# A change to a kernel

A Trainium2 kernel in Tile. Each change is traced through the code before it is run; then its result is given, and at the end why.

## The inputs

From the reference program:

~~~python
kernel_name = 'mk_gnn_resnorm_d1_gnn_r8_7450f4'
_drawn_inputs = setup_inputs
def setup_inputs(seed: int=0):
    np.random.seed(seed)
    _w = jnp.asarray
    def _rec_inputs():
        import jax
        import jax.numpy as jnp
        _gk = jax.random.key(seed)
        x = -0.0002117 + 1 * jax.random.normal(jax.random.fold_in(_gk, 1), (12500, 256), jnp.float32)
        src = jax.random.randint(jax.random.fold_in(_gk, 2), (200000,), 0, 12500, jnp.int32)
        dst = jnp.minimum((12500 * jax.random.uniform(jax.random.fold_in(_gk, 3), (200000,)) ** 2.0).astype(jnp.int32), 99999)
        _o = jnp.argsort(dst, stable=True)
        src = src[_o]
        dst = dst[_o]
        return (x, src, dst)
    x, src, dst = _rec_inputs()
    def _L0_gnn_setup():
        import jax, jax.numpy as jnp
        import numpy as np
        N_NODES = 12500
        N_EDGES = 200000
        D_FEAT = 256
        HIDDEN = 256
        OUT = 256
        def _glorot(key, shape):
            fan_in, fan_out = shape
            lim = np.sqrt(6.0 / (fan_in + fan_out))
            return jax.random.uniform(key, shape, jnp.float32, -lim, lim)
        def _sage_conv(x, src, dst, W_l, b_l, W_r):
            msgs = x[src]
            agg = jax.ops.segment_sum(msgs, dst, num_segments=N_NODES)
            deg = jax.ops.segment_sum(jnp.ones((src.shape[0],), x.dtype), dst, num_segments=N_NODES)
            mean = agg / jnp.maximum(deg, 1.0)[:, None]
            return mean @ W_l + b_l + x @ W_r
        key = jax.random.key(seed)
        ks = jax.random.split(key, 8)
        x = jax.random.normal(ks[0], (N_NODES, D_FEAT), jnp.float32)
        edge_index = jax.random.randint(ks[1], (2, N_EDGES), 0, N_NODES, jnp.int64)
        return {'x': x, 'edge_index': edge_index, 'W1_l': _glorot(ks[2], (D_FEAT, HIDDEN)), 'b1': jnp.zeros((HIDDEN,), jnp.float32), 'W1_r': _glorot(ks[3], (D_FEAT, HIDDEN)), 'W2_l': _glorot(ks[4], (HIDDEN, HIDDEN)), 'b2': jnp.zeros((HIDDEN,), jnp.float32), 'W2_r': _glorot(ks[5], (HIDDEN, HIDDEN)), 'W3': _glorot(ks[6], (HIDDEN, OUT)), 'b3': jnp.zeros((OUT,), jnp.float32)}
    _L0_gnn_all = _L0_gnn_setup()
    _L0_gnn_in = {k: v for k, v in _L0_gnn_all.items() if k in ('W1_l', 'b1', 'W1_r', 'W2_l', 'b2', 'W2_r', 'W3', 'b3')}
    del _L0_gnn_all
    return {'x': x, 'src': src, 'dst': dst, 'L0_gnn_W1_l': _L0_gnn_in['W1_l'], 'L0_gnn_b1': _L0_gnn_in['b1'], 'L0_gnn_W1_r': _L0_gnn_in['W1_r'], 'L0_gnn_W2_l': _L0_gnn_in['W2_l'], 'L0_gnn_b2': _L0_gnn_in['b2'], 'L0_gnn_W2_r': _L0_gnn_in['W2_r'], 'L0_gnn_W3': _L0_gnn_in['W3'], 'L0_gnn_b3': _L0_gnn_in['b3']}
def setup_inputs(seed=0):
    import zlib
    import numpy as np
    out = dict(_drawn_inputs(seed))
    spreads = {'L0_gnn_b1': (0.0, 0.1), 'L0_gnn_b2': (0.0, 0.1), 'L0_gnn_b3': (0.0, 0.1)}
    factors = {}
    for name, (base, spread) in spreads.items():
        noise = np.random.default_rng([zlib.crc32(name.encode()), seed]).standard_normal(out[name].shape)
        drawn = base * np.exp(spread * noise) if base else spread * noise
        out[name] = jnp.asarray(drawn.astype(out[name].dtype))
    for name, factor in factors.items():
        out[name] = (out[name] * factor).astype(out[name].dtype)
    return out
~~~

## The kernel

This version passes the check below. Parts that the changes do not touch are left out, as marked.

~~~python
from contextlib import ExitStack
from itertools import chain, islice
import concourse.bass as bass
import concourse.tile as tile
from concourse import mybir
from concourse._compat import with_exitstack
F32 = mybir.dt.float32
F32R = mybir.dt.float32r
F16 = mybir.dt.float16
BF16 = mybir.dt.bfloat16
I32 = mybir.dt.int32
U16 = mybir.dt.uint16
U8 = mybir.dt.uint8
AF = mybir.ActivationFunctionType
OP = mybir.AluOpType
PSUM = bass.MemoryType.PSUM
DRAM = bass.MemoryType.DRAM
DVE = mybir.EngineType.DVE
ACT = mybir.EngineType.Activation
PE = mybir.EngineType.PE
POOL = mybir.EngineType.Pool
IN_ORDER = mybir.DependencyInfo(mybir.DependencyClass.NoSync, mybir.DependencyReason.DATA)
LANDED = mybir.DependencyInfo(mybir.DependencyClass.Sync, mybir.DependencyReason.DATA)
P = 128
LN_EPS = 1e-5
def kernel_body(tc, x, src, dst, w1l, b1, w1r, w2l, b2, w2r, w3, b3, out):
    args = (x, src, dst, w1l, b1, w1r, w2l, b2, w2r, w3, b3, out)
    with tc.tile_pool(name="flag", bufs=1) as pool:
        flag = pool.tile([1, 1], I32, name="flag")
        by_runs(tc, *args, flag)
        unfit = tc.nc.values_load(
            flag[0:1, 0:1], min_val=0, max_val=1,
            skip_runtime_bounds_check_because="it is clamped to 0..1 where it is made")
    with tc.If(unfit > 0):
        by_sorting(tc, *args)
@with_exitstack
def by_runs(
    ctx: ExitStack,
    tc: tile.TileContext,
    x: bass.AP,
    src: bass.AP,
    dst: bass.AP,
    w1l: bass.AP,
    b1: bass.AP,
    w1r: bass.AP,
    w2l: bass.AP,
    b2: bass.AP,
    w2r: bass.AP,
    w3: bass.AP,
    b3: bass.AP,
    out: bass.AP,
    flag: bass.AP,
):
    nc = tc.nc
    N, D = x.shape
    E = src.shape[0]
    NB = -(-N // P)
    NC = D // P
    NP = NB // 2
    G, W = 4, 32
    NT = -(-E // P)
    NG = -(-NT // G)
    CH = -(-NT // P)
    FAR = 1 << 20
    SLACKS = [(0, 7), (NT - 64, 4), (NT - 16, 2), (NT - 6, 1)]
    RB = 8
    RN = RB * P
    assert D % P == 0 and E % 2 == 0 and G * W == P and NB % 2 == 0
    def slack(t):
        return [by for since, by in SLACKS if since <= t][-1]
    def at_least(t):
        return N * (max(t - slack(t), 0) / NT) ** 2 - 2
    def at_most(t):
# ... lines 74 to 80 stand in the diff
    lows = [before_node(n0, G) for n0, _ in COUNTED]
    highs = [min(t for t in range(0, NT, G) if at_least(t) >= n1) for _, n1 in COUNTED]
    FROM1, FROM2 = before_node(HOT1, 2 * G), before_node(HOT2, 2 * G)
    NONE1, NONE2 = before_node(HOT1, G), before_node(HOT2, G)
    HT = highs[-1]
    HC = -(-HT // P)
    FIRST = P
    ROOMS = [5, 5, 7, 7] + [5] * 5 + [7] * 5 + [9] * 5 + [10] * 4
    WIDEST = max(ROOMS)
    assert HT <= 32 * len(ROOMS) and lows[1] >= FIRST
    def room(t):
        return ROOMS[t // 32]
    C0 = FROM1 // P
    MIXED2 = (FROM2, FROM2 + -(-(highs[-1] - FROM2) // (2 * G)) * 2 * G)
    PAIRS = 9 * P
    groups = [(t, 2) for t in range(FROM1, PAIRS, 2 * G)] + [(t, 1) for t in range(PAIRS, NT, G)]
    n_pairs = (PAIRS - FROM1) // (2 * G)
    first2 = groups.index((FROM2, 2))
    assert MIXED2[1] <= PAIRS
    LAST, SOON = 2, 4 * G
    LATE0 = (NB - LAST) * P
    assert FROM2 + SOON <= MIXED2[1] and groups[first2 + 1] == (FROM2 + 2 * G, 2)
    last_h, missed = {}, {}
    consts = ctx.enter_context(tc.tile_pool(name="consts", bufs=1))
    dram = ctx.enter_context(tc.tile_pool(name="dram", bufs=1, space=DRAM))
    h_d = dram.tile([NB * P, D], F32, name="h_d")
    x2_d = dram.tile([P, NB, 2, D], F32, name="x2_d")
    h2_d = dram.tile([P, NB, 2, D], F32, name="h2_d")
    xw_d = dram.tile([P, NB, D], F32, name="xw_d")
    CW = DN + WIDEST
    count_d = [dram.tile([P, NP, CW], U16, name=f"count{g}_d") for g in (1, 2, 3)]
    counted_only = ExitStack()
    ctx.enter_context(counted_only)
    count_tables = counted_only.enter_context(tc.tile_pool(name="count_tables", bufs=1, side="right"))
    src_t = consts.tile([P, (CH - C0) * P], I32, name="src_t")
    lo_t = consts.tile([P, (CH - C0) * P], BF16, name="lo_t")
    lo_t2 = consts.tile([P, MIXED2[1] - MIXED2[0]], BF16, name="lo_t2")
    lo2 = consts.tile([P, len(groups)], F32, name="lo2")
    low_t = count_tables.tile([P, HT], BF16, name="low_t")
    spans = [(lows[g] // P, -(-highs[g] // P)) for g in range(NCG)]
    tiles_of = [highs[g] - lows[g] for g in range(NCG)]
    after_from = [max(t, FIRST - G) for t in lows]
    def by_group(widths, dtype, name):
        t = count_tables.tile([P, sum(widths)], dtype, name=name)
        return t, [t[:, sum(widths[:i]):sum(widths[:i + 1])] for i in range(len(widths))]
    tables, key_t = by_group(tiles_of, F32, "tables")
    unit_t = count_tables.tile([P, HT], F32, name="unit_t")
    unit_b = count_tables.tile([P, HT], BF16, name="unit_b")
    _, after_t = by_group([highs[g] - after_from[g] for g in range(NCG)], BF16, "afters")
    assert all(t % G == 0 for t in (*lows, *highs, *after_from))
    ident = consts.tile([P, P], F32, name="ident")
    LW = 130
    lanes_5 = consts.tile([P, 5, LW // 5 + 2], F16, name="lanes_5")
    lanes_4 = count_tables.tile([P, P, G], BF16, name="lanes_4")
    assert NP % 7 == 0
    lane_b = consts.tile([P, P], BF16, name="lane_b")
    SW = max(WIDEST * NP, P + WIDEST, DN)
    steps = count_tables.tile([P, SW], F16, name="steps")
    assert WIDEST * NP <= DN
    ones = consts.tile([P, 1], F32, name="ones")
    zeros_b = consts.tile([P, P], BF16, name="zeros_b")
    hist = consts.tile([P, HC, WIDEST], BF16, name="hist")
    start = consts.tile([P, HC], F32, name="start")
    TESTS = 16
    bad = consts.tile([P, TESTS], F32, name="bad")
    nc.vector.memset(bad, 0.0)
    n_tests = 0
    def test(p=P, p0=0):
        nonlocal n_tests
        n_tests += 1
        assert n_tests <= TESTS
        return bad[p0:p0 + p, n_tests - 1:n_tests]
    early = ctx.enter_context(tc.tile_pool(name="early", bufs=1))
    chosen_pool = ctx.enter_context(tc.tile_pool(name="chosen", bufs=1))
    NGOT = 4
    DW = D + 4
    got = [early.tile([P, G, DW], F32, name=f"got{i}") for i in range(NGOT)]
    X0 = DW - D
    sums = early.tile([P, NC, RN + P], F32, name="sums")
    spare = early.tile([P, RN + P], F32, name="spare")
    degs = spare[0:1]
    lists = early.tile([P, max(len(groups), sum(tiles_of[N1:]))], I32, name="lists")
    place = lists[0:1, :len(groups)]
    offs, at = [], 0
    for g, n in enumerate(tiles_of):
        if g == N1:
            at = 0
        offs.append(spare[32:33, at:at + n].bitcast(I32) if g < N1 else lists[32:33, at:at + n])
        at += n
    assert sum(tiles_of[:N1]) <= RN + P
# ... lines 171 to 208 left out
    class Gathers:
        def __init__(self, table, second):
            self.table, self.second = table, second
            self.width = D if second else D + 1
            self.hot = HOT2 if second else HOT1
# ... lines 214 to 296 left out
    HELD = [counts[1], counts[0], counts[1], counts[0], counts[0]]
    SHARE = 0.3
# ... lines 299 to 303 left out
    work = ctx.enter_context(tc.tile_pool(name="work", bufs=2))
# ... lines 305 to 318 left out
    def layer(gathers, block, n_pieces, dense, room_for, left, late=iter(())):
        queue, waiting, done = [], [], set()
# ... lines 321 to 333 left out
        def begin():
# ... lines 335 to 337 left out
            if waiting and waiting[0][0] not in AHEAD_OF:
                return
            if waiting:
                b, *of = waiting.pop(0)
# ... lines 342 to 369 left out
        def summed(before):
# ... lines 371 to 375 left out
            while begun < left_after(before[0]):
                upto[begun] = len(adds)
                if begun >= early:
                    waiting.append((begun,))
                    early = begun + 1
                begun += 1
        filler = dense(waiting)
# ... lines 383 to 399 left out
        for i in range(i0, n - left):
            before = gathers.step()
            spend(ROUND)
            for part in range(3):
                if part == 2 and before:
                    summed(before)
                if part < 2:
                    pieces(part)
                fill(room_for * (part + 1) / 3, part == 0)
# ... lines 409 to 430 left out
        while queue or waiting:
# ... lines 432 to 447 left out
    def loaded(b, back, table):
# ... lines 449 to 451 left out
        if table is h2_d:
            tc.add_manual_dep(load.ins, rows_after, LANDED, reason="the first layer's last gathers")
        return rows
    AHEAD_OF = set()
    def splitting():
        bufs = 5
        order = [*range(HOT1 // P, NB, 2), *range(0, HOT1 // P, 2)]
        assert NB % 2 == 0 and (HOT1 // P) % 2 == 0
# ... lines 460 to 473 left out
        def multiplied(i, v, x_t):
# ... lines 475 to 488 left out
            nc.sync.dma_start(x2_d[:, b:b + 2], s)
# ... lines 490 to 502 left out
    def held(i):
        def of(b):
            return each[i][:, b // 2, :DN, b % 2]
        return of
# ... lines 507 to 518 left out
    def products(n0, counts_of, table, into):
# ... lines 520 to 541 left out
        for i, t in enumerate(into):
# ... lines 543 to 546 left out
    def count(g, to):
        lo_g = lows[g]
# ... lines 549 to 577 left out
        before = None
        for t in range(lo_g, highs[g]):
# ... lines 580 to 591 left out
            nc.tensor.matmul(ps[:, :w * NP], lhsT=s, rhs=r[:, :w * NP], start=j == 0 and alone,
                             stop=j == n_in - 1, skip_group_check=not alone)
            of = ps[:, :w * NP].rearrange("p (d s) -> p s d", s=NP)
            if t < FIRST:
                if j == n_in - 1:
                    into = near[:, :, bass.ds(off_near.at(t - j), w)]
                    nc.vector.tensor_tensor(into, into, of, op=OP.add)
            else:
                copies.append(nc.scalar.copy(to[:, :, bass.ds(off_act.at(t), w)], of).ins)
                if len(copies) > 1:
                    tc.add_manual_dep(copies[-1], copies[-2].name, IN_ORDER, reason="later nodes' counts come last")
            yield count_cost(t)
            before = s, aft
            if t == FIRST - 1:
                seen = work.tile([P, NP // 7], F32, name="seen", bufs=1)
                for b in range(0, NP, 7):
                    nc.scalar.copy(to[:, b:b + 7, :NEAR], near[:, b:b + 7, :NEAR])
                    nc.vector.tensor_reduce(seen[:, b // 7:b // 7 + 1], each[1][:, b:b + 7, :NEAR],
                                            axis=mybir.AxisListType.XYZ, op=OP.add)
                    yield 0.0, 1.6, 1.4
                seen_ps = count_pool.tile([P, 512], F32, name="count_ps")
                nc.tensor.matmul(seen_ps[0:1, :NP // 7], lhsT=ones, rhs=seen, start=True, stop=True)
                n_seen = work.tile([1, 1], F32, name="n_seen", bufs=1)
                nc.vector.tensor_reduce(n_seen, seen_ps[0:1, :NP // 7], axis=mybir.AxisListType.X, op=OP.add)
                nc.vector.tensor_scalar(test(1), n_seen, float(FIRST * P), None, op0=OP.not_equal)
                yield COST_REST
    def degrees(blocks):
        ps = beside_pool.tile([P, DN], F32, name="beside_ps")
        for b in range(blocks):
            n0 = b * P
            chunks = [c for c in range(HC) if at_most((c + 1) * P) + WIDEST > n0 and at_least(c * P) <= n0 + P]
            for c in chunks:
                begins = work.tile([P, P + WIDEST], BF16, name="begins")
                nc.vector.tensor_scalar(begins, steps[:, :P + WIDEST], start[:, c:c + 1], float(WIDEST - n0),
                                        op0=OP.subtract, op1=OP.is_equal)
                for k in range(WIDEST):
                    nc.tensor.matmul(ps[:, b:b + 1], lhsT=begins[:, WIDEST - k:WIDEST - k + P],
                                     rhs=hist[:, c, k:k + 1], start=c == chunks[0] and k == 0,
                                     stop=c == chunks[-1] and k == WIDEST - 1)
                yield COST_DEGREES
        deg = work.tile([P, blocks], F32, name="d_deg", bufs=1)
        nc.vector.tensor_scalar(deg, ps[:, :blocks], 1.0, None, op0=OP.max)
        nc.vector.reciprocal(rdeg[:, :blocks], deg)
    COST_DEGREES, COST_REST, COST_SPLIT = (0.5, 0.25, 0.0), (0.0, 0.0, 0.3), (0.95, 1.25, 0.7)
    COST_TURN, COST_AHEAD = (0.5, 0.0, 0.37), (0.95, 0.0, 0.0)
    COST_PRODUCT = (1.0, 0.0, 0.62)
    def count_cost(t):
        n = room(t) * NP
        on_dve = 0.40 + 0.00026 * n
        if t < FIRST:
            return n / 2350, on_dve + (0.5 if t % G == G - 1 else 0.0), 0.0
        return n / 2350 + 0.06, on_dve + 0.1, 0.24 + 0.00094 * n
    def mixed(*parts):
        left = [[what, whole, 0.0] for what, whole in parts]
        while left:
            p = min(left, key=lambda p: p[2] / p[1])
            cost = next(p[0], None)
            if cost is None:
                left.remove(p)
            else:
                p[2] += max(cost)
                yield cost
    def moved(out, in_):
        for b0 in range(0, NP, 7):
            nc.sync.dma_start(out[:, b0:b0 + 7], in_[:, b0:b0 + 7])
            yield COST_REST
    def dense(waiting, made):
        ready = []
        for p in made:
            if isinstance(p[0], float):
                yield p
            else:
                ready.append(p)
        waiting.extend(ready)
    def counting(*gs):
        def one_by_one():
            for g in gs:
                yield from count(g, HELD[g])
        return one_by_one(), sum(max(count_cost(t)) for g in gs for t in range(lows[g], highs[g]))
    def moving(out, in_):
# ... lines 672 to 678 stand in the diff
        soon_src = work.tile([P, SOON], I32, name="soon_src", tag="d_deg", bufs=1)
        soon_key = work.tile([P, SOON], F32, name="soon_key", tag="begins")
        soon_far = work.tile([P, SOON], F32, name="soon_far", tag="begins")
        e = FROM2 - C0 * P
        nc.vector.tensor_copy(soon_key, src_t[:, e:e + SOON])
        nc.vector.tensor_scalar(soon_src, soon_key, float(LATE0 - 1), None, op0=OP.min)
        nc.vector.tensor_scalar(soon_key, soon_key, -float(LATE0), None, op0=OP.add)
        nc.vector.tensor_scalar(soon_far, soon_key, 0.0, 1000.0, op0=OP.is_ge, op1=OP.mult)
        nc.vector.tensor_tensor(soon_lo, soon_far, lo_t2[:, :SOON], op=OP.add)
        yield COST_REST
        ps = [count_pool.tile([P, 512], F32, name="count_ps") for _ in range(LAST)]
        live = range(NONE2, FROM2 + SOON)
        for t in live[::2]:
            c = t - FROM2
            from_last = work.tile([P, 2, LAST * P], BF16, name="from_last", tag="low")
            for k in range(2):
                nc.vector.tensor_scalar(from_last[:, k], steps[:, :LAST * P], soon_key[:, c + k:c + k + 1], None,
                                        op0=OP.is_equal)
            to = work.tile([P, 2, W], BF16, name="to", tag="aft")
            nc.vector.tensor_tensor(to, lo_t2[:, c:c + 2].unsqueeze(2).to_broadcast([P, 2, W]),
                                    lane_b[:, :W].unsqueeze(1).to_broadcast([P, 2, W]), op=OP.is_equal)
            for k in range(2):
                for i in range(LAST):
                    at = (t + k - live.start) * W
                    nc.tensor.matmul(ps[i][:, at:at + W], lhsT=from_last[:, k, i * P:(i + 1) * P], rhs=to[:, k],
                                     start=True, stop=True)
            yield 0.3, 0.9, 0.0
        for i in range(LAST):
            part = work.tile([P, len(live), W], BF16, name="missed", tag="x_sb")
            nc.scalar.copy(part, ps[i][:, :len(live) * W].rearrange("p (t w) -> p t w", w=W))
            missed[i] = part
        yield 0.0, 0.0, 0.9
    def stages_1(waiting):
        nonlocal rows_pool, wide_pool
        nc.vector.memset(counts[0][:, :, DN:], 0.0)
        pair_cost = max(COST_SPLIT) + max(COST_AHEAD) + 2 * max(COST_TURN)
        yield [counting(3), (chain(testing(), degrees(HOT1 // P)), 42.0 + 12.0),
               (splitter, (NB // 2 - n_split / 4) * pair_cost)]
        split_only.close()
        rows_pool = layer_1.enter_context(tc.tile_pool(name="rows_1", bufs=1))
        wide_pool = rows_pool
        into = [rows_pool.tile([P, NC, 256], F32, name=f"sums_{i}", bufs=1) for i in range(2)]
        nc.vector.memset(counts[1][:, :, DN:], 0.0)
        counted_2, cost_2 = counting(2)
        yield [passed(waiting, 1536, held(0), x2_d, into), (chain(late_rows(), counted_2), cost_2 + 7.0),
# ... lines 724 to 732 stand in the diff
        yield [passed(waiting, 2048, held(0), h2_d, into)]
        for g in range(1, 4):
            yield [passed(waiting, COUNTED[g][0], streamed(count_d[g - 1]), h2_d, into)]
    def staged(stages):
        def run(waiting):
            for parts in stages(waiting):
                yield from mixed(*parts)
        return run
    def load_rows(table, n_rows, b, name, tag=None, pool=None):
        t = (pool or work).tile([P, D], F32, name=name, tag=tag or name)
        n = min(P, n_rows - b * P)
        if n < P:
            nc.vector.memset(t, 0.0)
        nc.sync.dma_start(t[:n], table[b * P:b * P + n, :])
        return t
    def transposed(t, ps, name, tag=None, relu=False):
        for c in range(NC):
            nc.tensor.transpose(ps[:, c], t[:, c * P:(c + 1) * P], ident)
        s = work.tile([P, NC, P], F32, name=name, tag=tag or name)
        nc.scalar.activation(s, ps[:, :NC], AF.Relu if relu else AF.Copy)
        return s
    def ring(b):
        r = (b % RB) * P
        return sums[:, :, r:r + P], degs[:, r:r + P]
    def overlap(b, with_deg):
        if b % RB == 0:
            s, d = ring(b)
            nc.vector.tensor_add(s, s, sums[:, :, RN:])
            nc.scalar.copy(sums[:, :, RN:], zeros)
            if with_deg:
                nc.vector.tensor_add(d, d, degs[:, RN:])
                nc.scalar.copy(degs[:, RN:], zeros[0:1, 0])
    def settled(op, since):
        for add in adds[since:]:
            tc.declare_no_dep(op.ins, add, reason="these sums are of later blocks")
        tc.add_manual_dep(op.ins, adds[since - 1].name, LANDED, reason="the block's sums")
    def sage(b, agg, since, wl, own):
        ps = block_bank()
        for c in range(NC):
            product = nc.tensor.matmul(ps[:, 0], lhsT=agg[:, c], rhs=wl[:, c], start=c == 0,
                                       stop=c == NC - 1)
            if since:
                settled(product, since)
        if since:
            settled(nc.scalar.copy(agg, zeros), since)
        given.add(b)
        nc.vector.scalar_tensor_tensor(own, ps[:, 0], rdeg[:, b:b + 1], own, op0=OP.mult, op1=OP.add)
        return own
    def block_bank():
        if block_pool is None:
            t = mixed_pool.tile([P, 4, P], F32, name="block_ps", tag="mixed")
        else:
            t = block_pool.tile([P, 4, P], F32, name="block_ps")
        return t.rearrange("p (two a) l -> p two (a l)", two=2)
    def turned():
        t = block_bank()
        return t.rearrange("p two (a l) -> p (two a) l", l=P)
    def first_block(b, agg=None):
        assert b in AHEAD_OF
        own = work.tile([P, D], F32, name="own", bufs=3)
        nc.sync.dma_start(own, xw_d[:, b])
        of_ring = agg is None
        deg_row, since = None, None
        yield 0.0, 0.0, 0.0
        def summed(ps):
            nonlocal agg, deg_row, since
            overlap(b, True)
            agg, deg_row = ring(b)
            since = upto[b]
            r = (b % RB) * P
            settled(nc.tensor.transpose(ps[:, NC], spare[:, r:r + P], ident), since)
        def degree(ps):
            deg = work.tile([P, 1], F32, name="deg")
            nc.vector.tensor_scalar(deg, ps[:, NC, 0:1], 1.0, None, op0=OP.max)
            nc.vector.reciprocal(rdeg[:, b:b + 1], deg)
        known = of_ring and b in upto
        if known:
            ps = turned()
            summed(ps)
        nc.vector.tensor_add(own, own, biases[:, 0])
# ... lines 813 to 950 left out
    part = soon_done.tile([P, 1], I32, name="part")
    nc.gpsimd.iota(part, pattern=[[1, 1]], base=0, channel_multiplier=1)
# ... lines 953 to 962 left out
    def columns(t, cs, to, name, t0=0, a=None, b=None, bank=None, narrow=True):
# ... lines 964 to 998 left out
    def others(cs, hot, to, name, a=None, b=None, bank=None):
# ... lines 1000 to 1004 left out
    others(cold, HOT1, lo_t, "lo")
# ... lines 1006 to 1021 left out
    after = mixed_pool.tile([P, 4, P], F32, name="after", tag="mixed").rearrange("p a l -> p (a l)")[:, :len(groups)]
    nc.tensor.matmul(after, lhsT=sel, rhs=firsts, start=True, stop=False)
    nc.tensor.matmul(after, lhsT=sel0, rhs=firsts[0:1], start=False, stop=True)
    within = soon_done.tile([P, 1], I32, name="within")
    nc.vector.tensor_scalar(within, part, W - 1, None, op0=OP.bitwise_and)
    within_f = soon_done.tile([P, 1], F32, name="within_f")
    nc.vector.tensor_copy(within_f, within)
    first_tables = nc.vector.tensor_scalar(lo2, after, within_f, None, op0=OP.add)
    nc.vector.memset(ones, 1.0)
    nc.scalar.copy(sums.rearrange("p c n -> p (c n)"), zero.to_broadcast([P, NC * (RN + P)]))
    nc.scalar.copy(spare, zero.to_broadcast([P, RN + P]))
    in_order.close()
    def later(op):
        tc.add_manual_dep(op.ins, first_tables.ins.name, LANDED, reason="the first gathers' tables")
    ctx.enter_context(tc.manual_schedule(engines={PE, POOL}))
    gathers_1 = Gathers(x, False)
    splitter = splitting()
    n_split = 0
    def some_split(n):
        nonlocal n_split
        for _ in range(n):
            n_split += next(splitter, None) is not None
    def early_round():
        before = gathers_1.step()
        if before:
            gathers_1.summed(*before, set())
    early_round()
    some_split(EARLY_SPLITS[0])
    later(nc.vector.tensor_copy(steps, steps_f))
    later(nc.vector.tensor_copy(lanes_4, lane.unsqueeze(2).to_broadcast([P, P, G])))
    bits = soon_done.tile([P, HC, P], I32, name="bits")
    low = soon_done.tile([P, HC, P], F32, name="low")
    later(nc.vector.tensor_scalar(bits, src_i[:, :HC], P - 1, None, op0=OP.bitwise_and))
    nc.vector.tensor_copy(low, bits)
    columns(low, (0, HC), low_t, "low", 0, 0, HT, narrow=False)
    early_round()
    some_split(EARLY_SPLITS[1])
    high = soon_done.tile([P, HC, P], F32, name="high")
    bits = soon_done.tile([P, HC, P], I32, name="bits2")
    nc.vector.tensor_scalar(bits, src_i[:, :HC], 7, 1, op0=OP.arith_shift_right, op1=OP.bitwise_and)
    nc.vector.tensor_scalar(low, bits, 255.0, 1.0, op0=OP.mult, op1=OP.add)
    columns(low, (0, HC), unit_t, "unit", 0, 0, HT, narrow=False)
    nc.vector.tensor_copy(unit_b, unit_t)
    early_round()
    some_split(EARLY_SPLITS[2])
    nc.vector.tensor_scalar(bits, src_i[:, :HC], 8, None, op0=OP.arith_shift_right)
    nc.vector.tensor_copy(high, bits)
    later(nc.vector.tensor_copy(start[:, 0:1], fours_i))
    nc.vector.tensor_copy(start[:, 1:], first[:, 1:HC])
    f1 = later_on.tile([1, HC * P], F32, name="f1")
    later(nc.vector.tensor_copy(f1, f1_i))
    off_f = later_on.tile([1, HC * P], F32, name="off_f")
    ends_of = later_on.tile([P, 2, HC], F32, name="ends_of")
    nc.vector.tensor_copy(ends_of[:, 0], start)
    later(nc.vector.tensor_copy(ends_of[:, 1], nxt_i[:, :HC, P - 1]))
    all_keys = later_on.tile([P, HC, P], F32, name="all_keys")
    nc.vector.scalar_tensor_tensor(all_keys, dst_f[:, :HC], float(NP), high, op0=OP.mult, op1=OP.add)
    most_c = max(b - a for a, b in spans)
    ats = [later_on.tile([P, 2, HC], F32, name=f"at{i}") for i in range(2)]
    keys = [later_on.tile([P, most_c, P], F32, name=f"key{i}") for i in range(2)]
    def tables_of(g, bank=None):
        c0, c1 = spans[g]
        n = c1 - c0
        ats.reverse()
        at = ats[0]
        nc.vector.tensor_scalar(at[:, :, :n], ends_of[:, :, c0:c1], float(COUNTED[g][0]),
                                float(COUNTED[g][1]), op0=OP.max, op1=OP.min)
        nc.vector.tensor_scalar(at[:, :, :n], at[:, :, :n], float(NP), None, op0=OP.mult)
        for i, (to, name, since) in enumerate(((key_t[g], "key", lows[g]), (after_t[g], "aft", after_from[g]))):
            key = keys[i]
            nc.vector.tensor_tensor(key[:, :n], all_keys[:, c0:c1],
                                    at[:, i, :n].unsqueeze(2).to_broadcast([P, n, P]), op=OP.subtract)
            columns(key, (c0, c1), to, name, c0, since, highs[g], bank=bank, narrow=False)
        of = off_f[:, lows[g]:highs[g]]
        nc.vector.tensor_scalar(of, f1[:, lows[g]:highs[g]], float(COUNTED[g][0]), float(COUNTED[g][1]),
                                op0=OP.max, op1=OP.min)
        nc.vector.tensor_scalar(offs[g], of, -float(COUNTED[g][0]), None, op0=OP.add)
        if lows[g] < FIRST:
            nc.vector.tensor_scalar(offs[g][:, :FIRST - lows[g]], of[:, :FIRST - lows[g]],
                                    float(int(at_most(FIRST))), None, op0=OP.min)
    tables_of(3)
    early_round()
    some_split(EARLY_SPLITS[3])
    setup_ps.close()
    def count_bank():
        return count_pool.tile([P, 512], F32, name="count_ps").rearrange("p (a l) -> p a l", l=P)
    def testing():
        for g in (2, 1, 0, *range(N1, NCG)):
            tables_of(g, count_bank)
            yield 0.7, 3.0, 1.2
        others((MIXED2[0] // P, -(-MIXED2[1] // P)), HOT2, lo_t2, "lo2", *MIXED2, bank=count_bank)
        nc.vector.memset(zeros_b, 0.0)
        yield 0.5, 1.5, 0.0
        nxt_f = nxt_i.bitcast(F32)
        later(nc.vector.tensor_copy(nxt_f, nxt_i))
        nc.vector.scalar_tensor_tensor(scr, dst_f, 0.0, nxt_f, op0=OP.add, op1=OP.is_gt,
                                       accum_out=test())
        yield 0.0, 2.9, 0.0
        nc.vector.tensor_scalar(nxt_f, dst_f, float(N), None, op0=OP.is_lt)
        nc.vector.scalar_tensor_tensor(scr[:, C0:], rel[:, C0:], float(W), nxt_f[:, C0:], op0=OP.is_ge,
                                       op1=OP.mult, accum_out=test())
        yield 0.0, 2.4, 0.0
        scr2 = later_on.tile([P, len(groups)], F32, name="scr2")
        nc.vector.tensor_scalar(scr2, lo2, float(P), 0.0, op0=OP.is_ge, op1=OP.add,
                                accum_out=test())
        law, scr4 = (later_on.tile([1, NG], F32, name=name) for name in ("law", "scr4"))
        for sign in (-1, 1):
            for since, by in SLACKS:
                c = -(-since // G)
                later(nc.vector.tensor_scalar(law[:, c:], fours[:, c:], float(G) / NT,
                                              float(sign * by) / NT, op0=OP.mult, op1=OP.add))
            nc.vector.tensor_scalar(law, law, 0.0, None, op0=OP.max)
            nc.vector.tensor_tensor(law, law, law, op=OP.mult)
            nc.vector.tensor_scalar(scr4, f4[0:1], -float(sign), None, op0=OP.add)
            nc.vector.scalar_tensor_tensor(scr4, law, float(N), scr4, op0=OP.mult,
                                           op1=OP.is_gt if sign < 0 else OP.is_lt,
                                           accum_out=test(1))
            yield 0.0, 2.5, 0.0
        roomy = later_on.tile([P, HC], F32, name="roomy")
        nc.vector.memset(roomy, float(FAR))
        for t in range(0, HT, 32):
            n = min(32, HT - t)
            nc.vector.memset(roomy[t % P:t % P + n, t // P:t // P + 1], float(room(t)))
        yield 0.0, 2.2, 0.0
        nc.vector.tensor_tensor(rel[:, :HC], dst_f[:, :HC],
                                start.unsqueeze(2).to_broadcast([P, HC, P]), op=OP.subtract)
        nc.vector.scalar_tensor_tensor(scr[:, :HC], rel[:, :HC], 0.0,
                                       roomy.unsqueeze(2).to_broadcast([P, HC, P]),
                                       op0=OP.add, op1=OP.is_ge, accum_out=test())
        yield 0.0, 1.8, 0.0
        hist_f = later_on.tile([P, HC, WIDEST], F32, name="hist_f")
        for k in range(WIDEST):
            nc.vector.tensor_scalar(scr[:, :HC], rel[:, :HC], float(k), None, op0=OP.is_equal)
            nc.vector.tensor_reduce(hist_f[:, :, k], scr[:, :HC], axis=mybir.AxisListType.X, op=OP.add)
            yield 0.0, 1.4, 0.0
        nc.vector.tensor_copy(hist, hist_f)
        nc.vector.tensor_tensor(off_f[:, 1:], f1[:, 1:], f1[:, :-1], op=OP.subtract)
        nc.vector.tensor_tensor(off_f[:, FIRST - 1:FIRST], f1[:, FIRST:FIRST + 1],
                                f1[:, FIRST - G:FIRST - G + 1], op=OP.subtract)
        yield 0.0, 1.2, 0.0
        scr5, most = (t.rearrange("p c l -> p (c l)")[0:1, :HC * P] for t in (scr, nxt_f))
        nc.vector.tensor_scalar(scr5[:, FIRST:HT], off_f[:, FIRST:HT], 1.0, 0.0, op0=OP.is_lt, op1=OP.add,
                                accum_out=test(1))
        nc.vector.memset(most[:, FIRST - 1:FIRST + 1], float(room(FIRST - 1)))
        ends = [t for t in range(FIRST, HT) if t + 1 == HT or room(t + 1) != room(t)]
        for a, b in zip([FIRST - 1] + ends, ends):
            nc.vector.memset(most[:, a + 2:b + 2], float(room(b)))
        nc.vector.scalar_tensor_tensor(scr5[:, FIRST - 1:HT], off_f[:, FIRST - 1:HT], 0.0,
                                       most[:, FIRST - 1:HT], op0=OP.add, op1=OP.is_gt,
                                       accum_out=test(1))
        yield 0.0, 2.2, 0.0
    beside_pool = ctx.enter_context(tc.tile_pool(name="beside_ps", bufs=1, space=PSUM))
# ... lines 1174 to 1180 stand in the diff
    x_pool = ctx.enter_context(tc.tile_pool(name="x_in", bufs=3))
    h_pool = ctx.enter_context(tc.tile_pool(name="h_in", bufs=2))
    rows_pool = ctx.enter_context(tc.tile_pool(name="rows_2", bufs=1))
    wide_pool = ctx.enter_context(tc.tile_pool(name="wide_2", bufs=1, side="right"))
    PAIRS_IN, WIDE = 4, 6
    sums_a, sums_b = rows_pool.tile([P, NC, 256], F32, name="sums_a"), split[:, 0]
    w3_sb = split[:, 1]
    with tc.tile_pool(name="result", bufs=1) as su:
        bad_ps = block_bank()
        nc.tensor.matmul(bad_ps[0:1, 0, :TESTS], lhsT=ones, rhs=bad, start=True, stop=True)
        n_bad = su.tile([1, 1], F32, name="n_bad")
        nc.vector.tensor_reduce(n_bad, bad_ps[0:1, 0, :TESTS], axis=mybir.AxisListType.X, op=OP.add)
        nc.vector.tensor_scalar(flag, n_bad, 1.0, None, op0=OP.min)
    for t0 in range(NONE2, FROM2 + SOON, G):
        four = x_pool.tile([P, LAST, G, W], F32, name="missed_f", tag="x_in")
        for i in range(LAST):
            nc.scalar.copy(four[:, i], missed[i][:, t0 - NONE2:t0 - NONE2 + G])
        for k in range(G):
            missed[t0 + k] = four[:, :, k]
    gathers_2 = Gathers(h_d, True)
    gathers_2.step()
    loads.clear()
    w2l_sb, w2r_sb = weight(w2l, "w2l_sb", "wl", nc.sync), weight(w2r, "w2r_sb", "wr", nc.sync)
    loads.append(nc.sync.dma_start(biases[:, 0], b2[None, :].to_broadcast([P, D])))
    loads.append(nc.sync.dma_start(w3_sb, w3.rearrange("(c p) f -> p c f", p=P)))
    for late in loads:
        tc.add_manual_dep(late.ins, gathers_2.landing[0], LANDED, reason="the first gathers")
    layer(gathers_2, last_block, 6, staged(stages_2), 5.07, 14)
@with_exitstack
def by_sorting(
    ctx: ExitStack,
    tc: tile.TileContext,
    x: bass.AP,
    src: bass.AP,
    dst: bass.AP,
    w1l: bass.AP,
    b1: bass.AP,
    w1r: bass.AP,
    w2l: bass.AP,
    b2: bass.AP,
    w2r: bass.AP,
    w3: bass.AP,
    b3: bass.AP,
    out: bass.AP,
):
    nc = tc.nc
    N, D = x.shape
    E = src.shape[0]
    NB = -(-N // P)
    NC = D // P
    EP = max(p for p in range(1, P + 1) if E % p == 0)
    EC = E // EP
    NT = (E + NB * (P - 1)) // P
    NCHUNK = next(c for c in (4, 2, 1) if EC % c == 0)
    CW = EC // NCHUNK
    NONE = 128
    FAR = float((1 << 23) + P - 1)
    assert D % P == 0 and D + 1 <= 512 and NB <= P and P * NT < (1 << 23)
    consts = ctx.enter_context(tc.tile_pool(name="consts", bufs=1))
    dram = ctx.enter_context(tc.tile_pool(name="dram", bufs=1, space=DRAM))
    edges_d = dram.tile([P * NT, 1], I32, name="edges_d")
    h_d = dram.tile([NB * P, D], F32, name="h_d")
    edges_sb = consts.tile([P, NT], I32, name="edges_sb")
    rows = consts.tile([P, NT], I32, name="rows")
    lo_f = consts.tile([P, NT], F32, name="lo_f")
    block = consts.tile([1, NT], I32, name="block")
    diff = consts.tile([P, P], I32, name="diff")
    nc.gpsimd.iota(diff, pattern=[[1, P]], base=0, channel_multiplier=-1)
    lane = consts.tile([P, P], F32, name="lane")
    nc.gpsimd.iota(lane, pattern=[[1, P]], base=0, channel_multiplier=0,
                   allow_small_or_imprecise_dtypes=True)
    ident = consts.tile([P, P], F32, name="ident")
    nc.vector.tensor_scalar(ident, diff, 0.0, None, op0=OP.is_equal)
    ones = consts.tile([P, P], F32, name="ones")
    nc.vector.memset(ones, 1.0)
    def weight(w, name):
        t = consts.tile([P, NC, w.shape[1]], F32, name=name)
        nc.scalar.dma_start(t, w.rearrange("(c p) f -> p c f", p=P))
        return t
    w1l_sb, w1r_sb = weight(w1l, "w1l_sb"), weight(w1r, "w1r_sb")
# ... lines 1261 to 1295 left out
        before = sort.tile([P, P], F32, name="before")
        nc.vector.tensor_scalar(before, diff, 0.0, None, op0=OP.is_gt)
# ... lines 1298 to 1393 left out
    work = ctx.enter_context(tc.tile_pool(name="work", bufs=2))
# ... lines 1395 to 1524 left out
~~~

## The check

Each version is built for the chip and then run in the instruction-level simulator with its race detector on. The run must end, and the outputs must be finite and agree with the reference within bounds. A version can fail by a data race, a semaphore race, a deadlock, NaN or inf, wrong values, a read of memory that it has not written, or a refusal by the build. The simulator fills memory that was never written with NaN and refuses most reads of bytes that still belong to an earlier tile. Tile gives a tile its slot at its first write; tiles of one tag take their slots in the order in which the code first writes them, while other ready work may be reordered; a deadlock over slots is found when the kernel is built. The race detector takes semaphore waits and drains, with what follows from them, as order. Queue order serves between TensorE's matmuls and transposes, except in the row-tile case below; on another engine it does not order a compute instruction's write after an earlier compute instruction's read, whatever the distance. It also counts as data races, when nothing orders them, two engines on one PSUM bank and 32-partition quadrant, reads included; two matmuls from different row tiles of one tiling mode into one bank and quadrant; and two Pool instructions in which different Q7 cores both read or both write the same 16 partitions, the cores being counted from each operand's start partition. A wait on an engine's compute instruction covers its earlier compute instructions. Most reads of SBUF or PSUM bytes last written under another tensor's name are refused, padding included.

## Change 1, to the kernel above

~~~diff
--- before.py
+++ after.py
@@ -74,7 +74,7 @@
         return N * ((t + slack(t)) / NT) ** 2 + 2
     DN = 512
     COUNTED = [(0, 512), (512, 1024), (1024, 1536), (1536, 2048), (2048, 2560)]
-    HOT1, HOT2, N1 = 2048, 2560, 4
+    HOT1, HOT2, N1 = 2560, 2560, 5
     NCG = len(COUNTED)
     def before_node(n, step):
         return max(t for t in range(0, NT, step) if t == 0 or at_most(t) < n)
@@ -672,7 +672,6 @@
         return moved(out, in_), NP // 7 * max(COST_REST)
     def passed(waiting, n0, counts_of, table, into):
         return dense(waiting, products(n0, counts_of, table, into)), NB * max(COST_PRODUCT)
-    last_count = count(4, HELD[4])
     def late_rows():
         nonlocal soon_src
         assert SOON <= HOT1 // P
@@ -724,9 +723,8 @@
                moving(count_d[2], counts[0])]
         yield [passed(waiting, 1024, held(1), x2_d, into), counting(1), moving(count_d[1], counts[1])]
         yield [passed(waiting, 512, held(0), x2_d, into), counting(0), moving(count_d[0], counts[0])]
-        part = int(SHARE * tiles_of[4])
-        yield [passed(waiting, 0, held(1), x2_d, into),
-               (islice(last_count, part), part * max(count_cost(lows[4])))]
+        yield [passed(waiting, 0, held(1), x2_d, into), counting(4)]
+        yield [passed(waiting, 2048, held(0), x2_d, into)]
     def stages_2(waiting):
         into = sums_a, sums_b
         yield [passed(waiting, 0, held(1), h2_d, into)]
@@ -1174,7 +1172,7 @@
     rows_pool, wide_pool = None, None
     with ExitStack() as layer_1:
         count_pool = layer_1.enter_context(tc.tile_pool(name="count_ps", bufs=3, space=PSUM))
-        layer(gathers_1, first_block, 3, staged(stages_1), 5.05, 8, last_count)
+        layer(gathers_1, first_block, 3, staged(stages_1), 5.6, 8)
     rows_after = strips[-1]
     counted_only.close()
     block_pool = ctx.enter_context(tc.tile_pool(name="block_ps", bufs=3, space=PSUM))
~~~

### Trace

1. Diff, hunk by hunk.
 - Constants: `HOT1` 2048 → 2560 and `N1` 4 → 5. These feed `FROM1`, `NONE1`, `C0`, `groups`, `first2`, the shapes of `src_t`/`lo_t`/`lists`, the home of `offs[4]`, the `splitting` order, `degrees(HOT1 // P)`, and every use of `N1`.
 - `last_count = count(4, HELD[4])` is removed.
 - `stages_1`: the last stage runs `counting(4)` whole beside the pass at 0. A new stage passes 2048 from `held(0)` over `x2_d`.
 - `layer(gathers_1, ...)`: room 5.05 → 5.6, and no `late` iterator.

2. Tile ranges, with N=12500, NT=1563, slack 7. `before_node` gives lows 0, 308, 436, 540, 624. The `at_least` rule gives highs 324, 456, 556, 640, 716. `tiles_of` is therefore 324, 148, 120, 100, 92. `HC` = 6, and `HT` = 716 ≤ 32·23 = 736, so that assert holds.

3. Does the new `FROM1` break a build assert? `FROM1` = `FROM2` = 696, and `C0` moves from 4 to 5. There are 57 pair groups from 696 to 1152 and 103 single groups, 160 in all. `first2` = 0, and `groups[1]` is (704, 2) as asserted. `MIXED2` = (696, 720), and 696+16 = 712 ≤ 720. `SOON <= HOT1 // P` reads 16 ≤ 20. All hold.

4. Do the offsets still fit? `sum(tiles_of[:5])` = 784 ≤ 1152, so all five lie in `spare[32:33, ...]`, with group 4 at columns 692..783. `lists` is max(160, 0) = 160 wide, and `place` fits it. `degs` is `spare[0:1]`, a different partition, so the ring's degree sums do not overwrite row 32. The transposes of `spare` use only column 0 afterwards (`ps[:, NC, 0:1]`), which holds row 0, while the integer bits of row 32 go to column 32.

5. Degrees: `blocks` is now 20. Columns 16..19 of a 512-wide `beside_ps` are in range. Block 19 (nodes 2432..2559) needs tiles below 716, and the six chunks reach tile 768. `d_deg` grows by 16 bytes, while `src_t` loses 512 bytes and `lo_t` 256, so a space sum is not needed.

6. Count buffers. Group 3 goes to `counts[0]` and is passed at 1536; group 2 goes to `counts[1]`; group 1 to `counts[0]`; group 0 to `counts[1]`. During the pass at 0 from `held(1)`, `counting(4)` refills `counts[0]`, whose earlier content has been passed at 512 and moved to `count_d[0]`. The new pass at 2048 reads `held(0)` only in the next stage. That sequence is sound, and layer 2 finds group 4 in `counts[0]` as its `held(0)` pass expects.

7. Who makes the tables that `count(4)` reads? `tables`, `afters` and `offs` are filled only in `tables_of(g)`, through `columns(key, ..., to, ...)` for `key_t[g]` and `after_t[g]`. One call is `tables_of(3)`. The others are in `testing`:
 `for g in (2, 1, 0, *range(N1, NCG)): tables_of(g, count_bank)`.
 With `N1` = 4 the range was (4), so the trips were g = 2, 1, 0, 4. With `N1` = 5 and `NCG` = 5, `range(5, 5)` is empty and the trips are 2, 1, 0. Group 4 gets no call.

8. Could another line write those bytes? `tables_of` is defined after the early rounds, and its printed calls are those two. `lo_t2` is a separate tile. So columns 692..783 of `tables` and group 4's 92 columns in `afters` have no writer. `offs[4]` in `spare` was at least zeroed by `nc.scalar.copy(spare, zero...)`, so its registers would load 0, not the true offsets.

9. Does anything read them? `counting(4)` runs `count(4, HELD[4])` with `for t in range(lo_g, highs[g])`, tiles 624..715, building `s` and `aft` for each tile. The body that names `key_t` and `after_t` is left out, but these tables exist only for it, and it feeds `lhsT=s`. The first trip, t = 624, takes column 692 of `tables`, which holds the fill NaN. An equality against NaN could hide it and leave wrong counts for nodes 2048..2559, but the unwritten read comes before any such value.

10. Remaining places. The ring now starts at block 20, slot 20 % 8 = 4. `overlap` folds the spill first at block 24, and the spill area was zeroed. The assert `b in AHEAD_OF` for blocks 16..19 depends on hidden splitter lines, though the rest of the splitter, after the early `some_split` calls, is in the first stage. The drain of `layer` without `late` is left out; its default is `iter(())`.

11. Weighing. The missing `tables_of(4)` happens on every schedule and needs no race. Its first effect is a read of never-written table columns when group 4 is counted. NaN on the way, or wrong values if comparisons swallow it, are later faces of the same fault. The forecast is a failure by unwritten memory.

Verdict before the run: it reads memory that it has not written, or goes out of bounds (chance of passing: 4 in 100).

### Result

The version read memory that it had not written, or went out of bounds.

~~~text
RuntimeError: Attempt to read data for sbuf tensor tables_79 (id: 12) accessed memory that's uninitialized
~~~

## Trying a fix

Steps 7 and 9 already found this. The message names `tables_79`, the tile `tables`: columns 692..783 are `key_t[4]`, unwritten because `range(N1, NCG)` became `range(5, 5)`. A repair must restore `tables_of(4)` before `counting(4)`. The loop in `testing` does so and keeps `N1` at 5.

~~~diff
--- before.py
+++ after.py
@@ -1105,5 +1105,5 @@
         return count_pool.tile([P, 512], F32, name="count_ps").rearrange("p (a l) -> p a l", l=P)
     def testing():
-        for g in (2, 1, 0, *range(N1, NCG)):
+        for g in (2, 1, 0, 4):
             tables_of(g, count_bank)
             yield 0.7, 3.0, 1.2
~~~

The call fills `key_t[4]`, `after_t[4]` and `offs[4]` in the first stage, before the stage that counts group 4. The tile shapes stay as they were, so no space is added. `offs[4]` now lies in row 32 of `spare`, at columns 692..783, apart from the degree sums in row 0. What remains open is a fault in left-out lines that the first read hid, in the ring from block 20 or the longer chain of passes. Passing is likelier than not. Chance of passing: 72 in 100.

The patched version passed the check.

The run confirms that the one added call of `tables_of` is enough in the simulator; the patched version was not run on a chip. The patch cures the fault, since the missing tables and offsets are computed again, and the change stays whole. The literal 4 gives up the loop's link to `NCG`: a sixth entry in `COUNTED` would again get no tables. The printed lines show no other place to mend.

## Why change 1 failed

The deciding rule, that a version can fail by a read of memory that it has not written, comes from the check. Before the change `N1` = 4 gave group 4 its call of `tables_of`: in the printed lines `N1` splits where `offs` lives and also decides in `testing` which late groups get tables. Raising it to 5 moved `offs[4]` into `spare` and also took group 4 out of that loop, while `counting(4)` still counts it.

A chip would be harmed (not run): it would use leftover keys and, as `offs[4]`, the zeros from `nc.scalar.copy(spare, ...)`, so the counts of nodes 2048 to 2559 would be wrong.

The trace in hindsight. The forecast was right. Step 7 decided it by expanding `range(5, 5)` to nothing, and step 8 by finding no other printed writer. One remark in step 8 is inexact: `tables_of` is defined after three of the four `early_round()` calls, and the fourth follows `tables_of(3)`; nothing in the forecast rests on it. Step 9 rested on the left-out body of `count` for the read itself; the message confirms a read of `tables`, while the exact instruction stays likely rather than shown. Step 10 left `b in AHEAD_OF` and the drain of `layer` to unseen lines; the passing of the patched version, which keeps both as changed, settles them for the simulator.

To carry over. When a change moves a boundary constant so that an item joins the other class, expand every `range` that uses the constant with real numbers, and confirm that each table the moved item reads still has a call that writes it.
